# A change to a kernel

A Trainium2 kernel in Tile for eight cores. Each change is traced through the code before it is run; then its result is given, and at the end why.

## The inputs

From the reference program:

~~~python
kernel_name = 'mk_decoder_postln_d1_seqx_r8_79df36'
~~~

The reference program's inputs, by name, type and shape, before any split over the cores:

~~~text
x: bfloat16 [1, 1024, 128]
ctx_1024: bfloat16 [1, 6404, 128]
L0_attn_Wu: bfloat16 [128, 128]
L0_attn_bu: bfloat16 [128]
L0_attn_Wv: bfloat16 [128, 128]
L0_attn_bv: bfloat16 [128]
L0_attn_W1: bfloat16 [64, 64]
L0_attn_b1: bfloat16 [64]
L0_attn_W2: bfloat16 [64, 64]
L0_attn_b2: bfloat16 [64]
L0_attn_W3: bfloat16 [64, 128]
L0_attn_b3: bfloat16 [128]
L0_attn_Wo: bfloat16 [128, 128]
L0_attn_bo: bfloat16 [128]
L0_xattn_ln_l_w: bfloat16 [128]
L0_xattn_ln_l_b: bfloat16 [128]
L0_xattn_ln_c_w: bfloat16 [128]
L0_xattn_ln_c_b: bfloat16 [128]
L0_xattn_Wq: bfloat16 [128, 1024]
L0_xattn_Wkv: bfloat16 [128, 2048]
L0_xattn_Wo: bfloat16 [1024, 128]
L0_xattn_bo: bfloat16 [128]
L0_ffn_Wr: bfloat16 [8, 128]
L0_ffn_We: bfloat16 [8, 128, 128]
~~~

## The kernel

This version passes the check below.

~~~python
import math
import ml_dtypes
import numpy as np
import concourse.bass as bass
import concourse.tile as tile
from concourse import mybir
from concourse.kernels.custom_comms.mesh import tile_mesh_einops_device
BF = mybir.dt.bfloat16
F32 = mybir.dt.float32
ACT = mybir.ActivationFunctionType
ALU = mybir.AluOpType
AX = mybir.AxisListType
ENG = mybir.EngineType
C8 = ("core_a", "core_b", "hbm")
GROUPS = [list(range(8))]
EPS = 1e-5
CAP = 385
E11 = float(np.exp(11.0))
EM11 = float(np.exp(-11.0))
def input_shard_spec():
    return {
        "L0_attn_Wu": (None, C8),
        "L0_attn_bu": (C8,),
        "L0_attn_Wv": (None, C8),
        "L0_attn_bv": (C8,),
        "L0_attn_W3": (None, C8),
        "L0_attn_b3": (C8,),
        "L0_xattn_Wq": (None, C8),
        "L0_xattn_Wo": (C8, None),
    }
def _tables():
    bf = ml_dtypes.bfloat16
    L, E = 1024, 64
    pos = np.arange(L, dtype=np.float64)[:, None]
    div = np.exp(np.arange(0, E, 2, dtype=np.float64) * -(math.log(10000.0) / E))
    pe = np.zeros((L, E))
    pe[:, 0::2] = np.sin(pos * div)
    pe[:, 1::2] = np.cos(pos * div)
    peT = pe.T.astype(np.float32)
    hi = peT.astype(bf)
    lo = (peT - hi.astype(np.float32)).astype(bf)
    pe_hl = np.concatenate([hi, lo], 0)
    th = np.pi * (2 * np.arange(128) + 1) / 256.0
    r = np.arange(128)
    t = np.arange(256)
    fwd = np.concatenate([np.cos(np.outer(r, th)), -np.sin(np.outer(r, th))], 1)
    inv = np.concatenate([np.cos(np.outer(th, t)), -np.sin(np.outer(th, t))], 1) / 128.0
    eye = np.eye(128)
    cen = eye - 1.0 / 128
    up = np.triu(np.ones((128, 128)), 1)
    sel = np.tile(np.eye(16), (8, 1))
    sel2 = np.zeros((128, 12))
    sel2[:8, 0:4] = np.tile(np.eye(4), (2, 1))
    sel2[:16, 4:12] = np.tile(np.eye(8), (2, 1))
    dec = np.exp(-0.01 * (np.arange(8)[None, :] * 128 + np.arange(128)[:, None])).astype(np.float32)
    dhi = dec.astype(bf)
    dlo = (dec - dhi.astype(np.float32)).astype(bf)
    ca = np.concatenate([eye, fwd, dhi, dlo], 1).astype(np.float32).astype(bf)
    tp, tt = np.divmod(np.arange(128), 32)
    lowp = (tp[:, None] < tp[None, :]) * 1.0
    same = (tp[:, None] == tp[None, :]) * 1.0
    lowt = same * (tt[:, None] < tt[None, :])
    cb = np.concatenate([inv, cen, up, sel, sel2, lowp, same, lowt], 1).astype(np.float32).astype(bf)
    return pe_hl, ca, cb, np.tril(np.ones((8, 8)), -1).astype(np.float32).astype(bf)
def kernel(tc, ins, outs):
    nc = tc.nc
    out = outs[0]
    pe_np, ca_np, cb_np, lt_np = _tables()
    pe_d = nc.inline_tensor(pe_np, name="tab_pe")
    ca_d = nc.inline_tensor(ca_np, name="tab_ca")
    cb_d = nc.inline_tensor(cb_np, name="tab_cb")
    lt_d = nc.inline_tensor(lt_np, name="tab_lt")
    pid = nc.partition_id()
    with (
        tc.sbuf_pool(name="const", bufs=1) as cp,
        tc.sbuf_pool(name="work", bufs=1) as wp,
        tc.sbuf_pool(name="ptile", bufs=7) as pp,
        tc.sbuf_pool(name="ep", bufs=2) as ep,
        tc.psum_pool(name="psS", bufs=2) as psS,
        tc.psum_pool(name="psO", bufs=1) as psO,
        tc.psum_pool(name="psM", bufs=1) as psM,
        tc.manual_schedule(engines={ENG.PE, ENG.Activation, ENG.DVE}),
    ):
        turn = [0, False]
        def bank(dt=F32, n=512):
            turn[0] ^= 1
            t = "m" if turn[1] or turn[0] else "z"
            return psM.tile([128, n], dt, name=t, tag=t)
        def bankb():
            return bank(BF, 1024)
        def zbank():
            return psM.tile([128, 512], F32, name="z", tag="z")
        def obank():
            return psO.tile([128, 512], F32, name="oda"), psO.tile([128, 512], F32, name="odb")
        def sbank():
            return psS.tile([128, 2, 512], F32, name="S", tag="S")
        mm = nc.tensor.matmul
        V, A = nc.vector, nc.scalar
        pe = cp.tile([128, 1024], BF, name="pe")
        ca = cp.tile([128, 400], BF, name="ca")
        cb = cp.tile([128, 1180], BF, name="cb")
        lt = cp.tile([128, 8], BF, name="lt")
        x_nat = cp.tile([128, 8, 128], BF, name="x_nat")
        cx = cp.tile([128, 6, 128], BF, name="cx")
        cxe = cp.tile([128, 2, 128], BF, name="cxe")
        cxt = cp.tile([4, 128], BF, name="cxt")
        w1 = cp.tile([128, 64], BF, name="w1")
        w2 = cp.tile([128, 64], BF, name="w2")
        w3 = cp.tile([128, 16], BF, name="w3")
        b12 = cp.tile([128, 2], BF, name="b12")
        wuv = cp.tile([128, 32], BF, name="wuv")
        row = cp.tile([1, 48], BF, name="row")
        colsb = cp.tile([128, 6], BF, name="colsb")
        dec = cp.tile([128, 8], F32, name="dec")
        wo1 = cp.tile([128, 128], BF, name="wo1")
        wq = cp.tile([128, 128], BF, name="wq")
        wkv = cp.tile([128, 2, 1024], BF, name="wkv")
        wkvo = cp.tile([128, 2, 128], BF, name="wkvo")
        wo2 = cp.tile([128, 128], BF, name="wo2")
        wr_n = cp.tile([8, 128], BF, name="wr_n")
        we = cp.tile([128, 8, 128], BF, name="we")
        ctx = ins["ctx_1024"][0]
        def rowload(eng, a, n, name):
            eng.dma_start(row[0:1, a : a + n], ins[name][:].unsqueeze(0))
        def colload(eng, dst, name):
            eng.dma_start(dst, ins[name][:].unsqueeze(1))
        def dup(eng, dst, name, n):
            src = ins[name][:, :] if n > 1 else ins[name][:].unsqueeze(1)
            eng.dma_start(dst, src.unsqueeze(0).to_broadcast([2, 64, n]))
        nc.sync.dma_start(pe[:], pe_d[:, :])
        dup(nc.scalar, w1[:], "L0_attn_W1", 64)
        dup(nc.scalar, b12[:, 0:1], "L0_attn_b1", 1)
        nc.sync.dma_start(x_nat[:], ins["x"][0].rearrange("(p a) d -> p a d", a=8))
        nc.sync.dma_start(ca[:], ca_d[:, :])
        dup(nc.sync, w2[:], "L0_attn_W2", 64)
        dup(nc.gpsimd, b12[:, 1:2], "L0_attn_b2", 1)
        dup(nc.gpsimd, w3[:], "L0_attn_W3", 16)
        rowload(nc.gpsimd, 0, 16, "L0_attn_bu")
        rowload(nc.gpsimd, 16, 16, "L0_attn_bv")
        rowload(nc.gpsimd, 32, 16, "L0_attn_b3")
        nc.sync.dma_start(cx[:], ctx[bass.ds(pid * 768, 768), :].rearrange("(p j) d -> p j d", j=6))
        nc.sync.dma_start(wuv[:, 0:16], ins["L0_attn_Wu"][:, :])
        nc.sync.dma_start(wuv[:, 16:32], ins["L0_attn_Wv"][:, :])
        wkv_v = ins["L0_xattn_Wkv"][:, :].rearrange("d (g n) -> d g n", g=2)
        colload(nc.sync, colsb[:, 3:4], "L0_xattn_ln_c_w")
        colload(nc.sync, colsb[:, 4:5], "L0_xattn_ln_c_b")
        nc.sync.dma_start(wkv[:], wkv_v)
        nc.sync.dma_start(cb[:, 0:796], cb_d[:, 0:796])
        nc.sync.dma_start(wo1[:], ins["L0_attn_Wo"][:, :])
        nc.sync.dma_start(wq[:], ins["L0_xattn_Wq"][:, :])
        colload(nc.sync, colsb[:, 0:1], "L0_attn_bo")
        colload(nc.sync, colsb[:, 1:2], "L0_xattn_ln_l_w")
        colload(nc.sync, colsb[:, 2:3], "L0_xattn_ln_l_b")
        colload(nc.sync, colsb[:, 5:6], "L0_xattn_bo")
        nc.sync.dma_start(cxe[:], ctx[6144:6400, :].rearrange("(p j) d -> p j d", j=2))
        nc.sync.dma_start(cxt[:], ctx[6400:6404, :])
        nc.sync.dma_start(wkvo[:], wkv_v[:, :, bass.ds(pid * 128, 128)])
        nc.sync.dma_start(wo2[:], ins["L0_xattn_Wo"][:, :])
        nc.sync.dma_start(wr_n[:], ins["L0_ffn_Wr"][:, :])
        nc.sync.dma_start(cb[:, 796:1180], cb_d[:, 796:1180])
        nc.sync.dma_start(lt[:], lt_d[bass.ds(pid, 1), :].to_broadcast([128, 8]))
        ident = ca[:, 0:128]
        fwd = ca[:, 128:384]
        inv = cb[:, 0:512]
        cen = cb[:, 512:640]
        upm = cb[:, 640:768]
        sel = cb[:, 768:784]
        sel2 = [cb[0:8, 784:788], cb[0:16, 788:796]]
        A.preload_act_table_set("gelu_apprx_tanh_and_others")
        ones = cp.tile([128, 128], BF, name="ones")
        V.memset(ones[:], 1.0)
        w3z = cp.tile([128, 2, 16], BF, name="w3z")
        V.memset(w3z[:], 0.0)
        avg = cp.tile([128, 128], BF, name="avg")
        V.memset(avg[:], 1.0 / 128)
        epsb = cp.tile([128, 2], F32, name="epsb")
        V.memset(epsb[:, 0:1], EPS)
        V.memset(epsb[:, 1:2], EPS * EPS)
        mhalf = cp.tile([128, 16], F32, name="mhalf")
        V.memset(mhalf[:], -0.5)
        kTz = cp.tile([128, 4, 2, 128], BF, name="kTz")
        V.memset(kTz[:], 0.0)
        mone = cp.tile([128, 2], F32, name="mone")
        V.memset(mone[:], -1.0)
        econ = cp.tile([128, 2], F32, name="econ")
        V.memset(econ[:], float(np.e))
        def keep_warm(bk, n, w=2):
            for _ in range(n):
                mm(bk[:, 0 : 128 * w].rearrange("p (a b) -> p a b", a=w), ones[:], ones[:].unsqueeze(1).to_broadcast([128, w, 128]), start=True, stop=True, skip_group_check=True)
        keep_warm(bank(), 6, 4)
        def prsqrt(o, i, R, n):
            nc.gpsimd.tensor_scalar(o, i, EPS, None, op0=ALU.add)
            nc.gpsimd.tensor_tensor(o, o, mhalf[0:R, 0:n], op=ALU.pow)
        def stats(srcs, mv_):
            R = mv_.shape[0]
            sts = [ep.tile([128, 6], F32, name=f"bst{j}") for j in range(len(srcs))]
            for st, src in zip(sts, srcs):
                V.bn_stats(st[0:R, :], src)
            for j, st in enumerate(sts):
                V.bn_aggr(mv_[:, j, :], st[0:R, :])
        mvs = [wp.tile([128, 2, 2], F32, name=f"mv{h}") for h in range(3)]
        crs = [wp.tile([128, 2], F32, name=f"crs{h}") for h in range(3)]
        cns = [wp.tile([128, 2, 128], BF, name=f"cn{h}") for h in range(3)]
        cTs = [cp.tile([128, 256], BF, name=f"cT{h}") for h in range(3)]
        def cstat(h):
            stats([cx[:, 2 * h + j, :] for j in range(2)], mvs[h])
            prsqrt(crs[h][:], mvs[h][:, :, 1], 128, 2)
        def cnorm(h, eng):
            for j in range(2):
                eng.tensor_scalar(cns[h][:, j, :], cx[:, 2 * h + j, :], mvs[h][:, j, 0:1], crs[h][:, j : j + 1], op0=ALU.subtract, op1=ALU.mult)
        def ctransp(h, eng=None):
            ps = bankb()
            for j in range(2):
                nc.tensor.transpose(ps[:, j * 128 : j * 128 + 128], cns[h][:, j, :], ident)
            if eng is None:
                A.activation(cTs[h][:], ps[:, 0:256], ACT.Identity, bias=cols[:, 4:5], scale=cols[:, 3:4])
            else:
                eng.tensor_scalar(cTs[h][:], ps[:, 0:256], cols[:, 3:4], cols[:, 4:5], op0=ALU.mult, op1=ALU.add)
        kvS = [cp.tile([128, 8, 512], BF, name=f"kvS{h}") for h in range(3)]
        kvR = [cp.tile([128, 8, 512], BF, name=f"kvR{h}") for h in range(3)]
        def kv_unit(h, u, bk, eng, first=True):
            if u < 4:
                for g in range(2 if first else 0):
                    c0 = (2 * u + g) * 128
                    mm(bk[:, 256 * g : 256 * g + 256], wkv[:, 0, c0 : c0 + 128], cTs[h][:], start=True, stop=True, skip_group_check=True)
                dst = kvS[h][:, 2 * u : 2 * u + 2, 0:256]
                src = bk.rearrange("p (s c) -> p s c", s=2)
            else:
                j, q = divmod(u - 4, 2)
                if first:
                    mm(bk, cTs[h][:, 128 * j : 128 * j + 128], wkv[:, 1, q * 512 : q * 512 + 512], start=True, stop=True, skip_group_check=True)
                dst = kvS[h][:, 4 * q : 4 * q + 4, 256 + 128 * j : 384 + 128 * j]
                src = bk.rearrange("p (s c) -> p s c", s=4)
            if eng is not None:
                eng(dst, src)
        def kv_send(h):
            tile_mesh_einops_device(tc, kvR[h][:], kvS[h][:], rearrange="R p S f -> S p R f", replica_groups=GROUPS, stream=f"c{h % 2}")
        b12f = cp.tile([128, 2], F32, name="b12f")
        V.tensor_copy(b12f[:, 0:1], b12[:, 0:1])
        sc1 = sbank()
        for hf in range(2):
            hs = slice(64 * hf, 64 * hf + 64)
            mm(sc1[hs, 0, :], w1[:], pe[:, hf * 512 : hf * 512 + 512], start=True, stop=True, skip_group_check=True)
        h1 = wp.tile([128, 512], BF, name="h1")
        A.activation(h1[:], sc1[:, 0, :], ACT.Gelu_apprx_tanh, bias=b12f[:, 0:1])
        xT = cp.tile([128, 1024], BF, name="xT")
        xTv = xT[:].rearrange("d (p a) -> d a p", a=8)
        px = [bankb(), bankb()]
        pxv = [t[:, 0:512].rearrange("d (a p) -> d a p", a=4) for t in px]
        for i in range(4):
            nc.tensor.transpose(pxv[0][:, i, :], x_nat[:, i, :], ident)
        V.tensor_copy(xTv[:, 0:4, :], pxv[0])
        V.tensor_copy(b12f[:, 1:2], b12[:, 1:2])
        V.tensor_tensor(dec[:], ca[:, 384:392], ca[:, 392:400], op=ALU.add)
        for hf in range(2):
            hs = slice(64 * hf, 64 * hf + 64)
            mm(sc1[hs, 1, :], w2[hs, :], h1[hs, :], start=True, stop=True, skip_group_check=True)
        for i in range(4, 8):
            nc.tensor.transpose(pxv[1][:, i - 4, :], x_nat[:, i, :], ident)
        for hf in range(2):
            V.tensor_copy(w3z[64 * hf : 64 * hf + 64, hf, :], w3[64 * hf : 64 * hf + 64, :])
        V.tensor_copy(xTv[:, 4:8, :], pxv[1])
        cstat(0)
        h2 = wp.tile([128, 512], BF, name="h2")
        A.activation(h2[:], sc1[:, 1, :], ACT.Gelu_apprx_tanh, bias=b12f[:, 1:2])
        A.preload_act_table_set("natural_log_exp_and_others")
        oda, odb = obank()
        keep_warm(odb, 4)
        sc2 = sbank()
        ph = sc2[:, 0, 0:128].rearrange("p (a c) -> p a c", a=8)
        for tb in range(8):
            mm(ph[:, tb, :], h2[:, (tb % 4) * 128 : (tb % 4) * 128 + 128], w3z[:, tb // 4, :], start=(tb == 0), stop=False, skip_group_check=True)
        mm(ph, ones[0:1, :], row[0:1, 32:48].unsqueeze(1).to_broadcast([1, 8, 16]), start=False, stop=True, skip_group_check=True)
        hd = wp.tile([128, 8, 16], BF, name="hd")
        V.tensor_tensor(hd[:], ph, dec[:].unsqueeze(2).to_broadcast([128, 8, 16]), op=ALU.mult)
        pu = oda[:, 0:256].rearrange("p (a c) -> p a c", a=8)
        for tb in range(8):
            mm(pu[:, tb, :], xT[:, tb * 128 : tb * 128 + 128], wuv[:], start=(tb == 0), stop=False, skip_group_check=True)
        mm(pu, ones[0:1, :], row[0:1, 0:32].unsqueeze(1).to_broadcast([1, 8, 32]), start=False, stop=True, skip_group_check=True)
        vb = wp.tile([128, 8, 16], BF, name="vb")
        V.tensor_copy(vb[:], pu[:, :, 16:32])
        def spectrum(bk, src):
            pv = bk.rearrange("p (b a c) -> p b a c", b=2, a=8)
            for ri in range(2):
                mm(pv[:, ri], fwd[:, ri * 128 : ri * 128 + 128], src, start=True, stop=True, skip_group_check=True)
            return pv
        sc3 = sbank()
        pvh = spectrum(sc3[:, 0, 0:256], hd[:])
        pv = spectrum(odb[:, 0:256], vb[:])
        vri = wp.tile([128, 2, 8, 16], BF, name="vri")
        vsw = wp.tile([128, 2, 8, 16], BF, name="vsw")
        hri = wp.tile([128, 2, 8, 16], BF, name="hri")
        V.tensor_copy(vri[:], pv)
        A.copy(hri[:], pvh)
        A.activation(vsw[:, 0], pv[:, 1], ACT.Copy, scale=-1.0)
        A.copy(vsw[:, 1], pv[:, 0])
        ub = wp.tile([128, 8, 16], F32, name="ub")
        A.copy(ub[:], pu[:, :, 0:16])
        cols = cp.tile([128, 6], F32, name="cols")
        A.copy(cols[:, 3:5], colsb[:, 3:5])
        py = bank()
        pyv = py[:, 0:256].rearrange("p (b a c) -> p b a c", b=2, a=8)
        AC, VC = A.copy, V.tensor_copy
        kva, kvb_ = sbank(), sbank()
        keep_warm(kva[:, 1, :], 4)
        kbs = [oda[:], odb[:], kva[:, 0, :], kvb_[:, 0, :]]
        for k in range(8):
            for w, src in ((0, vri), (1, vsw)):
                n = 8 - k
                t = wp.tile([128, 2, 8, 16], BF, name=f"t{w}{k}")
                hb = hri[:, w, k, :].unsqueeze(1).unsqueeze(1).to_broadcast([128, 2, n, 16])
                V.tensor_tensor(t[:, :, 0:n, :], src[:, :, 0:n, :], hb, op=ALU.mult)
                mm(pyv[:, :, k:8, :], ident, t[:, :, 0:n, :], start=(k == 0 and w == 0), stop=(k == 7 and w == 1), skip_group_check=True)
            if k == 2:
                cnorm(0, V)
                ctransp(0)
        V.tensor_copy(cols[:, 0:3], colsb[:, 0:3])
        ys = wp.tile([128, 2, 8, 16], BF, name="ys")
        V.tensor_copy(ys[:], pyv)
        kv_unit(0, 0, kbs[0], AC)
        cstat(1)
        ps = bank()
        pc = ps[:, 0:128].rearrange("p (a c) -> p a c", a=8)
        for ri in range(2):
            mm(pc, inv[:, ri * 256 : ri * 256 + 128], ys[:, ri], start=(ri == 0), stop=False, skip_group_check=True)
        for ri in range(2):
            mm(pc[:, 1:8, :], inv[:, ri * 256 + 128 : ri * 256 + 256], ys[:, ri, 0:7, :], start=False, stop=(ri == 1), skip_group_check=True)
        for u in range(1, 3):
            kv_unit(0, u, kbs[u], AC)
        wm = wp.tile([128, 1], F32, name="wm")
        V.tensor_reduce(wm[:], wo1[:], axis=AX.X, op=ALU.add)
        yb = wp.tile([128, 8, 16], BF, name="yb")
        V.tensor_tensor(yb[:], pc, ub[:], op=ALU.mult)
        cstat(2)
        wqf = cp.tile([128, 128], BF, name="wqf")
        V.tensor_scalar(wqf[:], wq[:], cols[:, 1:2], 0.125, op0=ALU.mult, op1=ALU.mult)
        wmn = wp.tile([128, 128], BF, name="wmn")
        V.tensor_scalar(wmn[:], avg[:], wm[:], -1.0, op0=ALU.mult, op1=ALU.mult)
        ysend = wp.tile([16, 1024], BF, name="ysend")
        pt = bankb()
        for tb in range(8):
            nc.tensor.transpose(pt[0:16, tb * 128 : tb * 128 + 128], yb[:, tb, :], ident)
        V.tensor_copy(ysend[:, 0:512], pt[0:16, 0:512])
        V.tensor_copy(ysend[:, 512:1024], pt[0:16, 512:1024])
        for u in (3, 4):
            kv_unit(0, u, kbs[u % 4], AC)
        yT = cp.tile([128, 1024], BF, name="yT")
        tile_mesh_einops_device(tc, yT[:], ysend[:], repeat="R c n -> S (R c) n", replica_groups=GROUPS, stream="y")
        for u in range(5, 8):
            kv_unit(0, u, kbs[u % 4], AC)
        kv_send(0)
        cnorm(1, V)
        ctransp(1, V)
        ps = bank()
        mm(ps[:, 0:1], wq[:], colsb[:, 2:3], start=True, stop=True, skip_group_check=True)
        mm(ps[:, 1:2], cen, colsb[:, 0:1], start=True, stop=True, skip_group_check=True)
        mm(ps[:, 2:3], cen, colsb[:, 5:6], start=True, stop=True, skip_group_check=True)
        bcol = cp.tile([128, 3], F32, name="bcol")
        V.tensor_copy(bcol[:], ps[:, 0:3])
        V.tensor_scalar(bcol[:, 0:1], bcol[:, 0:1], 0.125, None, op0=ALU.mult)
        b_q, b_o1, b_o2 = [bcol[:, i : i + 1] for i in range(3)]
        kv_unit(1, 0, kbs[0], AC)
        kv_unit(1, 1, kbs[1], VC)
        kv_unit(1, 2, kbs[2], AC)
        kv_unit(1, 3, kbs[3], VC)
        cnorm(2, V)
        zs = cp.tile([128, 1024], F32, name="zs")
        qT = cp.tile([128, 1024], BF, name="qT")
        def zmm(dst, sl):
            mm(dst, cen, xT[:, sl], start=True, stop=False)
            mm(dst, wo1[:], yT[:, sl], start=False, stop=False)
            mm(dst, wmn[:], yT[:, sl], start=False, stop=True)
        s0 = slice(0, 256)
        pzb, pvb = bank(), bank()
        pz, pvar = pzb[:, 0:256], pvb[:, 0:256]
        zmm(pz, s0)
        sq = ep.tile([128, 256], BF, name="sq1")
        A.activation(sq[:], pz, ACT.Square, bias=b_o1)
        V.tensor_scalar(zs[:, s0], pz, b_o1, None, op0=ALU.add)
        keep_warm(oda, 4)
        zsb = ep.tile([128, 256], BF, name="zsb")
        V.tensor_copy(zsb[:], zs[:, s0])
        mm(pvar, avg[:], sq[:], start=True, stop=True)
        keep_warm(oda, 3)
        zt = sbank()
        mm(zt[:, 0, 0:256], wqf[:], zsb[:], start=True, stop=True)
        for u, bk in ((4, oda[:]), (5, odb[:]), (6, kvb_[:, 0, :])):
            kv_unit(1, u, bk, None)
        l2 = ep.tile([128, 256], F32, name="l2")
        A.activation(l2[:], pvar, ACT.Ln, bias=epsb[:, 1:2], scale=1.0 + EPS)
        A.activation(l2[:], l2[:], ACT.Exp, scale=-0.5)
        qf = ep.tile([128, 256], F32, name="qf")
        V.tensor_tensor(qf[:], zt[:, 0, 0:256], l2[:], op=ALU.mult)
        V.tensor_scalar(qT[:, s0], qf[:], b_q, None, op0=ALU.add)
        for u, bk, eng in ((4, oda[:], AC), (5, odb[:], VC), (6, kvb_[:, 0, :], AC)):
            kv_unit(1, u, bk, eng, False)
        wrT = cp.tile([128, 8], BF, name="wrT")
        vT = cp.tile([128, 128], BF, name="vT")
        Pts = [cp.tile([128, 256], BF, name=f"Pt{k}") for k in range(2)]
        kE = cp.tile([128, 256], BF, name="kE")
        vE = cp.tile([128, 2, 128], BF, name="vE")
        rTs = [cp.tile([8 * (k + 1), 128], BF, name=f"rT{k}") for k in range(2)]
        rhsX = cp.tile([128, 136], BF, name="rhsX")
        rhsA = cp.tile([128, 136], BF, name="rhsA")
        wrl = cp.tile([128, 8], BF, name="wrl")
        zown = cp.tile([128, 3, 32], F32, name="zown")
        xho = cp.tile([128, 96], BF, name="xho")
        xlo = cp.tile([128, 96], BF, name="xlo")
        xh3 = cp.tile([128, 256], BF, name="xh3")
        xl3 = cp.tile([128, 256], BF, name="xl3")
        RS = cp.tile([128, 8, 3, 32], BF, name="RS")
        Mall = cp.tile([96, 8, 8], BF, name="Mall")
        ma = cp.tile([96, 2, 8], BF, name="ma")
        def bg_kv():
            kv_unit(1, 7, bank()[:], VC)
            kv_send(1)
            ctransp(2, V)
            yield 1, 950
            for u in range(0, 8, 2):
                kv_unit(2, u, bank()[:], VC)
                kv_unit(2, u + 1, bank()[:], VC)
                yield 2, 1200
            kv_send(2)
        def rbc(ps, c, w):
            k = 0 if c == 0 else 1
            nb = 2 if c == 0 else 4
            for b in range(2):
                j = nb * w + (0 if c == 0 else 2 * (c - 1)) + b
                mm(ps[:, b * 128 : b * 128 + 128], sel2[k][:, j : j + 1].to_broadcast([8 * (k + 1), 128]), rTs[k][:], start=True, stop=True, skip_group_check=True)
        def norm1(k, chunks):
            nb = 2 * len(chunks)
            sqr = wp.tile([128, 512], BF, name="sqr")
            for n, c in enumerate(chunks):
                ps = bank()
                zmm(ps[:, 0:256], slice(256 + 256 * c, 512 + 256 * c))
                zc_ = zs[:, 256 + 256 * c : 512 + 256 * c]
                V.tensor_scalar(zc_, ps[:, 0:256], b_o1, None, op0=ALU.add)
                V.tensor_tensor(sqr[:, 256 * n : 256 * n + 256], zc_, zc_, op=ALU.mult)
                yield 1, 730
            ps = bank()
            for b in range(nb):
                mm(ps[:, b : b + 1], sqr[:, 128 * b : 128 * b + 128], avg[:, 0:1], start=True, stop=True, skip_group_check=True)
            rr = wp.tile([128, 8], F32, name="rr")
            V.tensor_scalar(rr[:, 0:nb], ps[:, 0:nb], 1.0 + EPS, EPS * EPS, op0=ALU.mult, op1=ALU.add)
            V.tensor_scalar(rr[:, nb : 2 * nb], ps[:, 0:nb], EPS, None, op0=ALU.add)
            nc.gpsimd.tensor_tensor(rr[:, 0 : 2 * nb], rr[:, 0 : 2 * nb], mhalf[:, 0 : 2 * nb], op=ALU.pow)
            yield 3, 150
            rhl = wp.tile([128, 16], BF, name="rhl")
            V.tensor_copy(rhl[:, 0 : 2 * nb], rr[:, 0 : 2 * nb])
            V.tensor_tensor(rhl[:, 2 * nb : 4 * nb], rr[:, 0 : 2 * nb], rhl[:, 0 : 2 * nb], op=ALU.subtract)
            yield 1, 200
            ps = bankb()
            nc.tensor.transpose(ps[0 : 4 * nb, 0:128], rhl[:, 0 : 4 * nb], ident)
            V.tensor_copy(rTs[k][:], ps[0 : 4 * nb, 0:128])
            yield 1, 130
        def latq(c):
            ps = bank()
            rbc(ps, c, 0)
            latr = wp.tile([128, 256], BF, name="latr")
            V.tensor_tensor(latr[:], zs[:, 256 + 256 * c : 512 + 256 * c], ps[:, 0:256], op=ALU.mult)
            yield 1, 340
            ps = bank()
            mm(ps[:, 0:256], wqf[:], latr[:], start=True, stop=True)
            V.tensor_scalar(qT[:, 256 + 256 * c : 512 + 256 * c], ps[:, 0:256], b_q, None, op0=ALU.add)
            yield 1, 400
        def tails(k):
            ps = bank()
            pst = ps[:, 0:256]
            for n, (p, h) in enumerate([(2 * k, 0), (2 * k, 1), (2 * k + 1, 0), (2 * k + 1, 1)]):
                mm(pst, kTz[:, p, h, :], qT[:, 256 * p : 256 * p + 256], start=(n == 0), stop=(n == 3), skip_group_check=True)
            yield 2, 0
            A.activation(Pts[k][:], pst, ACT.Exp)
            V.tensor_scalar(Pts[k][:], Pts[k][:], E11, EM11, op0=ALU.min, op1=ALU.max)
            yield 1, 200
        def bg_first():
            mve = wp.tile([128, 2, 2], F32, name="mve")
            mvt = wp.tile([4, 1, 2], F32, name="mvt")
            stats([cxe[:, j, :] for j in range(2)], mve)
            stats([cxt[:]], mvt)
            rse = wp.tile([128, 2], F32, name="rse")
            prsqrt(rse[:], mve[:, :, 1], 128, 2)
            rst = wp.tile([4, 1], F32, name="rst")
            prsqrt(rst[:], mvt[:, :, 1], 4, 1)
            V.memset(we[:, 0, 0:2], 0.0)
            nc.sync.dma_start(we[:], ins["L0_ffn_We"][:, :, :].rearrange("e d f -> d e f"))
            yield 1, 850
            yield from norm1(0, [0])
            cne = wp.tile([128, 2, 128], BF, name="cne")
            for j in range(2):
                V.tensor_scalar(cne[:, j, :], cxe[:, j, :], mve[:, j, 0:1], rse[:, j : j + 1], op0=ALU.subtract, op1=ALU.mult)
            cnt = wp.tile([4, 128], BF, name="cnt")
            V.tensor_scalar(cnt[:], cxt[:], mvt[:, 0, 0:1], rst[:], op0=ALU.subtract, op1=ALU.mult)
            yield 1, 450
            psb = bankb()
            for j in range(2):
                nc.tensor.transpose(psb[:, 128 * j : 128 * j + 128], cne[:, j, :], ident)
            nc.tensor.transpose(psb[:, 256:260], cnt[:], ca[0:4, 0:4])
            nc.tensor.transpose(psb[:, 264:272], wr_n[:], ca[0:8, 0:8])
            cTe = wp.tile([128, 260], BF, name="cTe")
            V.tensor_scalar(cTe[:], psb[:, 0:260], cols[:, 3:4], cols[:, 4:5], op0=ALU.mult, op1=ALU.add)
            V.tensor_copy(wrT[:], psb[:, 264:272])
            yield 1, 450
            ps = bank()
            mm(ps[:, 0:260], wkvo[:, 0, :], cTe[:], start=True, stop=True, skip_group_check=True)
            V.tensor_copy(kE[:], ps[:, 0:256])
            for p in range(4):
                for h in range(2):
                    hs = slice(64 * h, 64 * h + 64)
                    c0 = 64 * (p % 2) + 32 * h
                    V.tensor_copy(kTz[hs, p, h, c0 : c0 + 4], ps[hs, 256:260])
            yield 1, 850
            ps = bank()
            for j in range(2):
                mm(ps[:, 128 * j : 128 * j + 128], cTe[:, 128 * j : 128 * j + 128], wkvo[:, 1, :], start=True, stop=True, skip_group_check=True)
            for p in range(4):
                mm(ps[32 * p : 32 * p + 4, 256:384], cTe[:, 256:260], wkvo[:, 1, :], start=True, stop=True, skip_group_check=True)
            V.tensor_copy(vE[:], ps[:, 0:256].rearrange("p (j c) -> p j c", j=2))
            for p in range(4):
                V.tensor_copy(vT[32 * p : 32 * p + 4, :], ps[32 * p : 32 * p + 4, 256:384])
            yield 1, 800
            yield from latq(0)
            yield from tails(0)
            ps = bank()
            mm(ps[:, 0:8], cen, wrT[:], start=True, stop=True)
            V.tensor_copy(rhsX[:, 0:128], ident)
            V.tensor_copy(rhsX[:, 128:136], wrT[:])
            V.tensor_copy(rhsA[:, 0:128], cen)
            V.tensor_copy(rhsA[:, 128:136], ps[:, 0:8])
            V.tensor_tensor(wrl[:], ps[:, 0:8], rhsA[:, 128:136], op=ALU.subtract)
            yield 1, 450
            yield from norm1(1, [1, 2])
            yield from latq(1)
            yield from latq(2)
            yield from tails(1)
            nc.sync.dma_start(zown[:], zs[:].rearrange("c (p s t) -> c p s t", p=4, s=8)[:, 0:3, bass.ds(pid, 1), :].rearrange("c p s t -> c p (s t)"))
            yield 4, 0
            zo = zown[:].rearrange("c p t -> c (p t)")
            sqo = wp.tile([128, 96], BF, name="sqo")
            V.tensor_tensor(sqo[:], zo, zo, op=ALU.mult)
            yield 1, 170
            ps = bank()
            mm(ps[:, 0:96], avg[:], sqo[:], start=True, stop=True)
            lo = wp.tile([128, 96], F32, name="lo")
            yield 1, 0
            A.activation(lo[:], ps[:, 0:96], ACT.Ln, bias=epsb[:, 0:1])
            yield 1, 0
            A.activation(lo[:], lo[:], ACT.Exp, scale=-0.5)
            yield 1, 0
            V.tensor_tensor(lo[:], lo[:], zo, op=ALU.mult)
            V.tensor_scalar(xho[:], lo[:], b_o2, None, op0=ALU.add)
            V.scalar_tensor_tensor(xlo[:], lo[:], b_o2, xho[:], op0=ALU.add, op1=ALU.subtract)
            yield 1, 600
            ps = bank()
            rbc(ps, 2, 1)
            x1 = wp.tile([128, 256], F32, name="x1")
            V.tensor_tensor(x1[:], zs[:, 768:1024], ps[:, 0:256], op=ALU.mult)
            yield 1, 340
            V.tensor_scalar(xh3[:], x1[:], b_o2, None, op0=ALU.add)
            yield 1, 250
            V.scalar_tensor_tensor(xl3[:], x1[:], b_o2, xh3[:], op0=ALU.add, op1=ALU.subtract)
            yield 1, 400
        mask3 = cp.tile([128, 2, 8], BF, name="mask3")
        NQ = 256
        def einops(o, i, **kw):
            tile_mesh_einops_device(tc, o, i, replica_groups=GROUPS, stream="e", **kw)
        def proj(p, os):
            on = ep.tile([128, NQ], BF, name="on")
            ld = ep.tile([128, NQ], F32, name="ld")
            yield 1, 0
            A.activation(ld[:], os[:, 1, :], ACT.Ln)
            yield 1, 0
            A.activation(ld[:], ld[:], ACT.Exp, scale=-1.0)
            yield 1, 0
            V.tensor_tensor(on[:], os[:, 0, :], ld[:], op=ALU.mult)
            yield 1, 340
            ps = bank()
            mm(ps[:, 0:NQ], wo2[:], on[:], start=True, stop=True)
            pout = ep.tile([128, NQ], BF, name="pout")
            V.tensor_copy(pout[:], ps[:, 0:NQ])
            einops(RS[:, :, p, :], pout[:], rearrange="R c (S n) -> S c R n")
            yield 1, 340
        def route(E, T, n, lg, mk, mk1, dm, rsd, eb):
            m8 = ep.tile([T, n, 8], F32, name=f"m8{n}")
            lgv = lg[:, :, 0:8]
            E.tensor_scalar(eb, lg[:, :, 8], EPS, EPS * EPS, op0=ALU.mult, op1=ALU.add)
            for i in range(n):
                V.max(m8[:, i, :], lgv[:, i, :])
            V.tensor_tensor(mk, lgv, m8[:, :, 1:2].to_broadcast([T, n, 8]), op=ALU.is_ge)
            E.tensor_tensor(dm, m8[:, :, 1], m8[:, :, 0], op=ALU.subtract)
            V.tensor_tensor(mk1, lgv, m8[:, :, 0:1].to_broadcast([T, n, 8]), op=ALU.is_ge)
            E.tensor_tensor(dm, dm, rsd, op=ALU.mult)
        def weights(E, T, n, wt, kp, mk1, dm, t1, u1):
            E.tensor_tensor(wt, mk1, u1.unsqueeze(2).to_broadcast([T, n, 8]), op=ALU.mult)
            E.tensor_tensor(kp, kp, t1.unsqueeze(2).to_broadcast([T, n, 8]), op=ALU.mult)
            E.tensor_tensor(wt, wt, dm.unsqueeze(2).to_broadcast([T, n, 8]), op=ALU.add)
            E.tensor_tensor(wt, wt, kp, op=ALU.mult)
        def ffn_own():
            G, T = nc.gpsimd, 96
            turn[1] = True
            ps = bank()
            mm(ps[:, 0:T], ident, xho[:], start=True, stop=False)
            mm(ps[:, 0:T], ident, xlo[:], start=False, stop=False)
            for r in range(8):
                mm(ps[:, 0:T], cen, RS[:, r, :, :].rearrange("c p t -> c (p t)"), start=False, stop=(r == 7))
            zh = wp.tile([128, T], BF, name="zho")
            zl = wp.tile([128, T], BF, name="zlo")
            sq = wp.tile([128, T], BF, name="sqo2")
            V.tensor_copy(zh[:], ps[:, 0:T])
            V.tensor_tensor(zl[:], ps[:, 0:T], zh[:], op=ALU.subtract)
            V.tensor_tensor(sq[:], zh[:], zh[:], op=ALU.mult)
            yield 1, 450
            zb = zbank()
            zv = zb[0:T, 0:137].rearrange("p (a f) -> p a f", a=1)
            mm(zb[0:T, 0:136], zh[:], rhsX[:], start=True, stop=False, skip_group_check=True)
            mm(zb[0:T, 0:136], zl[:], rhsX[:], start=False, stop=False, skip_group_check=True)
            mm(zb[0:T, 136:137], sq[:], avg[:, 0:1], start=False, stop=True, skip_group_check=True)
            lg = wp.tile([T, 1, 9], F32, name="lgo")
            V.tensor_copy(lg[:], zv[:, :, 128:137])
            rsd = wp.tile([T, 1], F32, name="rsdo")
            eb = wp.tile([T, 1], F32, name="ebo")
            dm = wp.tile([T, 1], F32, name="dmo")
            mk = wp.tile([T, 1, 8], BF, name="mko")
            mk1 = wp.tile([T, 1, 8], F32, name="mk1o")
            prsqrt(rsd[:], lg[:, :, 8], T, 1)
            route(G, T, 1, lg, mk[:], mk1[:], dm[:], rsd[:], eb[:])
            einops(Mall[:].rearrange("p s e -> p (s e)"), mk[:, 0, :], repeat="R p e -> S p (R e)")
            yield 2, 400
            t1 = wp.tile([T, 1], F32, name="t1o")
            u1 = wp.tile([T, 1], F32, name="u1o")
            G.tensor_tensor(dm[:], econ[0:T, 0:1], dm[:], op=ALU.pow)
            G.tensor_scalar(t1[:], dm[:], 1.0, None, op0=ALU.add)
            G.tensor_scalar(u1[:], dm[:], -1.0, 1.0, op0=ALU.mult, op1=ALU.add)
            G.tensor_tensor(t1[:], t1[:], mone[0:T, 0:1], op=ALU.pow)
            yield 2, 0
            ml = wp.tile([T, 8, 8], BF, name="ml")
            V.tensor_tensor(ml[:], Mall[:], lt[0:T, :].unsqueeze(2).to_broadcast([T, 8, 8]), op=ALU.mult)
            with nc.allow_low_precision(reason="counts up to 8"):
                for k, src in ((0, Mall), (1, ml)):
                    V.tensor_reduce(ma[:, k, :], src[:].rearrange("p s e -> p e s"), axis=AX.X, op=ALU.add)
            yield 1, 350
            pp_ = zb[0:T, 288:296]
            mm(pp_, cb[0:T, 796 : 796 + T], ma[:, 0, :], start=False, stop=False, skip_group_check=True)
            mm(pp_, cb[0:T, 924 : 924 + T], ma[:, 1, :], start=False, stop=False, skip_group_check=True)
            mm(pp_, cb[0:T, 1052 : 1052 + T], mk[:, 0, :], start=False, stop=True, skip_group_check=True)
            kp = wp.tile([T, 1, 8], F32, name="kpo")
            V.scalar_tensor_tensor(kp[:, 0, :], pp_, float(CAP) - 0.5, mk[:, 0, :], op0=ALU.is_lt, op1=ALU.mult)
            wt = wp.tile([T, 1, 8], F32, name="wto")
            weights(G, T, 1, wt[:], kp[:], mk1[:], dm[:], t1[:], u1[:])
            yield 2, 100
            prs = []
            for g in range(2):
                pr = wp.tile([T, 4, 128], BF, name=f"pro{g}")
                ps = bank()
                mm(ps[0:T, :], zh[:], we[:, g * 4 : g * 4 + 4, :].rearrange("d e f -> d (e f)"), start=True, stop=True)
                V.tensor_tensor(pr[:], ps[0:T, :].rearrange("p (e f) -> p e f", e=4), wt[:, 0, 4 * g : 4 * g + 4].unsqueeze(2).to_broadcast([T, 4, 128]), op=ALU.mult)
                prs.append(pr)
                yield 1, 620
            for g in range(2):
                for e in range(4):
                    mm(zb[0:T, 0:128], ca[0:T, 0:T], prs[g][:, e, :], start=False, stop=(g == 1 and e == 3), skip_group_check=True)
            yield 1, 0
            mv2 = wp.tile([T, 1, 2], F32, name="mv2o")
            rs3 = wp.tile([T, 1], F32, name="rs3o")
            stats([zb[0:T, 0:128]], mv2)
            G.tensor_tensor(rs3[:], mv2[:, :, 1], eb[:], op=ALU.add)
            G.tensor_tensor(rs3[:], rs3[:], mhalf[0:T, 0:1], op=ALU.pow)
            yield 2, 300
            ob = wp.tile([T, 128], BF, name="obo")
            oall = wp.tile([T, 8, 128], BF, name="oall")
            V.tensor_scalar(ob[:], zb[0:T, 0:128], mv2[:, 0, 0:1], rs3[:], op0=ALU.subtract, op1=ALU.mult)
            einops(oall[:].rearrange("p s f -> p (s f)"), ob[:], repeat="R p f -> S p (R f)")
            ov = out[0, 0:768, :].rearrange("(p s t) f -> p t s f", p=3, s=8)
            for p in range(3):
                nc.sync.dma_start(ov[p], oall[32 * p : 32 * p + 32, :, :])
            yield 1, 260
        def last_pass(os):
            tss = [slice(i * 128, i * 128 + 128) for i in range(2)]
            Sa, Sb = sbank(), sbank()
            keep_warm(Sa[:, 1, :], 8)
            on = ep.tile([128, NQ], BF, name="on")
            V.tensor_tensor(on[:], os[0][:], os[1][:], op=ALU.mult)
            pout = ep.tile([128, NQ], BF, name="pout")
            rs = ep.tile([128, NQ], BF, name="rs")
            a16 = ep.tile([16, NQ], BF, name="a16")
            at = ep.tile([128, NQ], BF, name="at")
            pw = obank()
            for t, ts, eng in zip(pw, tss, (A.copy, V.tensor_copy)):
                mm(t[:, 0:128], wo2[:], on[:, ts], start=True, stop=True)
                eng(pout[:, ts], t[:, 0:128])
            einops(rs[:], pout[:], rearrange="R (S a) n -> S (R a) n")
            zi = [zbank(), bank()]
            pps = [z[:, 288:296] for z in zi]
            for z, pp_, ts in zip(zi, pps, tss):
                mm(z[:, 0:136], xh3[:, ts], rhsX[:], start=True, stop=False, skip_group_check=True)
                mm(z[:, 0:136], xl3[:, ts], rhsX[:], start=False, stop=False, skip_group_check=True)
                mm(pp_, ones[0:96, :], ma[:, 0, :], start=False, stop=False, skip_group_check=True)
            zts = [Sa[:, 0, 0:NQ], Sb[:, 0, 0:NQ]]
            for zt_ in zts:
                mm(zt_, ident, xh3[:], start=True, stop=False)
                mm(zt_, ident, xl3[:], start=False, stop=False)
            keep_warm(Sa[:, 1, :], 6)
            pw = obank()
            for t, ts, eng in zip(pw, tss, (A.copy, V.tensor_copy)):
                mm(t[0:16, 0:128], sel, rs[:, ts], start=True, stop=True)
                eng(a16[:, ts], t[0:16, 0:128])
            einops(at[:], a16[:], repeat="R c n -> S (R c) n")
            keep_warm(Sa[:, 1, :], 10)
            for zt_ in zts:
                mm(zt_, cen, at[:], start=False, stop=True)
            zh = ep.tile([128, NQ], BF, name="zh")
            sq = ep.tile([128, NQ], BF, name="sq2")
            A.activation(sq[:], zts[0], ACT.Square)
            V.tensor_copy(zh[:], zts[1])
            for z, ts in zip(zi, tss):
                mm(z[:, 0:136], at[:, ts], rhsA[:], start=False, stop=False, skip_group_check=True)
                mm(z[:, 128:136], at[:, ts], wrl[:], start=False, stop=True, skip_group_check=True)
            px = list(obank())
            keep_warm(px[0], 2)
            for z, ts in zip(zi, tss):
                mm(z[:, 136:137], sq[:, ts], avg[:, 0:1], start=False, stop=True, skip_group_check=True)
            px += [sbank()[:, 0, :], sbank()[:, 0, :]]
            for k in range(4):
                mm(px[k][:, 0:512], zh[:, tss[k // 2]], we[:, 4 * (k % 2) : 4 * (k % 2) + 4, :].rearrange("d e f -> d (e f)"), start=True, stop=True)
            lg = ep.tile([128, 2, 9], F32, name="lg")
            for i in range(2):
                V.tensor_copy(lg[:, i, :], zi[i][:, 128:137])
            rsd = ep.tile([128, 2], F32, name="rsd")
            eb = ep.tile([128, 2], F32, name="eb")
            A.activation(rsd[:], lg[:, :, 8], ACT.Ln, bias=epsb[:, 0:1])
            A.activation(rsd[:], rsd[:], ACT.Exp, scale=-0.5)
            dm = ep.tile([128, 2], F32, name="dm")
            mk1 = ep.tile([128, 2, 8], F32, name="mk1")
            route(V, 128, 2, lg, mask3[:], mk1[:], dm[:], rsd[:], eb[:])
            A.activation(dm[:], dm[:], ACT.Exp)
            mm(pps[0], upm, mask3[:, 0, :], start=False, stop=True, skip_group_check=True)
            mm(pps[1], upm, mask3[:, 1, :], start=False, stop=False, skip_group_check=True)
            mm(pps[1], ones[:], mask3[:, 0, :], start=False, stop=True, skip_group_check=True)
            t1 = ep.tile([128, 2], F32, name="t1")
            u1 = ep.tile([128, 2], F32, name="u1")
            wt = ep.tile([128, 2, 8], F32, name="wt")
            kp = ep.tile([128, 2, 8], F32, name="kp")
            V.tensor_scalar(t1[:], dm[:], 1.0, None, op0=ALU.add)
            V.tensor_scalar(u1[:], dm[:], -1.0, 1.0, op0=ALU.mult, op1=ALU.add)
            for i in range(2):
                V.scalar_tensor_tensor(kp[:, i, :], pps[i], float(CAP) - 0.5, mask3[:, i, :], op0=ALU.is_lt, op1=ALU.mult)
            V.reciprocal(t1[:], t1[:])
            weights(V, 128, 2, wt[:], kp[:], mk1[:], dm[:], t1[:], u1[:])
            prs = [ep.tile([128, 4, 128], BF, name=f"pr{k}") for k in range(4)]
            for e in range(4):
                A.activation(prs[3][:, e, :], px[3][:, 128 * e : 128 * e + 128], ACT.Copy, scale=wt[:, 1, 4 + e : 5 + e])
            mv2 = [ep.tile([128, 1, 2], F32, name=f"mv2{i}") for i in range(2)]
            rs3 = ep.tile([128, 2], F32, name="rs3")
            ob = ep.tile([128, 2, 128], BF, name="ob")
            def prod(k):
                i, g = divmod(k, 2)
                if k < 3:
                    V.tensor_tensor(prs[k][:], px[k][:, 0:512].rearrange("p (e f) -> p e f", e=4), wt[:, i, 4 * g : 4 * g + 4].unsqueeze(2).to_broadcast([128, 4, 128]), op=ALU.mult)
                for e in range(4):
                    mm(zi[i][:, 0:128], ident, prs[k][:, e, :], start=False, stop=(k in (1, 2) and e == 3), skip_group_check=True)
            def norm3(i):
                stats([zi[i][:, 0:128]], mv2[i])
                A.activation(rs3[:, i : i + 1], mv2[i][:, 0, 1:2], ACT.Ln, bias=eb[:, i : i + 1])
                A.activation(rs3[:, i : i + 1], rs3[:, i : i + 1], ACT.Exp, scale=-0.5)
            def store(i):
                V.tensor_scalar(ob[:, i, :], zi[i][:, 0:128], mv2[i][:, 0, 0:1], rs3[:, i : i + 1], op0=ALU.subtract, op1=ALU.mult)
                nc.sync.dma_start(out[0, 768 + 128 * i : 896 + 128 * i, :], ob[:, i, :])
            prod(0)
            prod(1)
            prod(3)
            prod(2)
            norm3(0)
            norm3(1)
            store(0)
            store(1)
        def ktile(s):
            if s >= 48:
                return kE[:, 128 * (s - 48) : 128 * (s - 48) + 128], vE[:, s - 48, :]
            h, t = divmod(s, 16)
            r, j = divmod(t, 2)
            return kvR[h][:, r, 128 * j : 128 * j + 128], kvR[h][:, r, 256 + 128 * j : 384 + 128 * j]
        def qk(i):
            p, b = divmod(i, 25)
            S = psS.tile([128, 2, 2, NQ], F32, name="S", tag="S")
            for j in range(2):
                kt = ktile(b * 2 + j)[0]
                for c in range(2):
                    for h in range(2):
                        hs = slice(64 * h, 64 * h + 64)
                        mm(S[64 * c : 64 * c + 64, h, j, :], kt[hs, 64 * c : 64 * c + 64], qT[hs, p * NQ : p * NQ + NQ], start=True, stop=True, skip_group_check=True)
            return S
        ods = {0: None}
        def av(i):
            p, b = divmod(i, 25)
            if b == 0:
                ods[p] = [t[:].rearrange("p (o n) -> p o n", o=2) for t in obank()]
            od, P = ods[p], Ps.pop(i)
            for j in range(2):
                s = b * 2 + j
                vt = ktile(s)[1]
                for oi in range(2):
                    if oi == 1 and i in Ds and j == 0:
                        continue
                    for rh in range(2):
                        rs_ = slice(64 * rh, 64 * rh + 64)
                        for h in range(2):
                            w = vt[rs_, 64 * h : 64 * h + 64] if oi == 0 else ones[rs_, 0:64]
                            x_ = Ds[i][rs_, h, :] if oi == 1 and i in Ds else P[rs_, h, j, :]
                            mm(od[rh][64 * h : 64 * h + 64, oi, :], w, x_, start=(s == 0 and oi == 0), stop=(s == 49 and (rh == 1 or p > 0)), skip_group_check=True)
            if b == (24 if p == 0 else 20):
                for oi in range(2):
                    for h in range(2):
                        t0 = 64 * (p % 2) + 32 * h
                        ts = slice(t0, t0 + 4)
                        w = vT[ts, 64 * h : 64 * h + 64] if oi == 0 else ones[ts, 0:64]
                        mm(od[0][64 * h : 64 * h + 64, oi, :], w, Pts[p // 2][ts, :], start=False, stop=(p == 0), skip_group_check=True)
        def evac(p):
            od = ods[p]
            o1 = ep.tile([128, 2, NQ], F32, name="o1")
            os = ep.tile([128, 2, NQ], F32, name="os")
            if p < 3:
                V.tensor_copy(o1[:], od[1])
                V.tensor_tensor(os[:], od[0], o1[:], op=ALU.add)
                return os
            ld = ep.tile([128, NQ], F32, name="ld")
            A.copy(o1[:, 1], od[1][:, 1])
            V.tensor_tensor(os[:, 1], od[0][:, 1], o1[:, 1], op=ALU.add)
            V.tensor_copy(o1[:, 0], od[0][:, 0])
            V.tensor_tensor(os[:, 0], od[1][:, 0], o1[:, 0], op=ALU.add)
            A.activation(ld[:], os[:, 1, :], ACT.Ln)
            A.activation(ld[:], ld[:], ACT.Exp, scale=-1.0)
            return os[:, 0, :], ld
        N, LAG = 100, 3
        Ss = {0: qk(0), 1: qk(1)}
        Ps = {}
        bgs = [[bg_kv(), 0, None], [bg_first(), 1, None]]
        pending = []
        nxt = 0
        hold = False
        credit = [0]
        def av_next():
            k = pending.pop(0)
            av(k)
            if k % 25 == 24:
                p = k // 25
                return p, evac(p)
            return None
        Ds = {}
        def work(i):
            credit[0] = min(credit[0] + 620, 900)
            for b in list(bgs):
                while credit[0] > 0 and b[1] <= i:
                    try:
                        w, c = next(b[0])
                        b[1] = i + w
                        credit[0] -= c
                    except StopIteration:
                        bgs.remove(b)
                        if b[2]:
                            bgs.append([b[2](), i + 3, None])
                        break
            return credit[0] < 340
        for i in range(N):
            P = pp.tile([128, 2, 2, NQ], BF, name="P")
            A.activation(P[:], Ss.pop(i)[:], ACT.Exp)
            V.tensor_scalar(P[:], P[:], E11, EM11, op0=ALU.min, op1=ALU.max)
            Ps[i] = P
            if i + 2 < N:
                Ss[i + 2] = qk(i + 2)
            busy = work(i)
            if i < 98 and (not busy or (i % 2 == 0 and i < 96)):
                Ds[i] = pp.tile([128, 2, NQ], BF, name="Pd")
                if not busy:
                    credit[0] -= 340
                (nc.gpsimd if busy else V).tensor_tensor(Ds[i][:], P[:, :, 0, :], P[:, :, 1, :], op=ALU.add)
            while nxt <= i - (LAG if i < 90 else 2 if i < 95 else 1):
                pending.append(nxt)
                nxt += 1
            if hold:
                hold = False
            else:
                for _ in range(2):
                    if pending:
                        done = av_next()
                        if done:
                            bgs.append([proj(*done), i + 2, ffn_own if done[0] == 2 else None])
                            credit[0] -= 1200
                            hold = True
                            break
        pending += range(nxt, N)
        while pending:
            done = av_next()
        while bgs:
            for _ in bgs.pop(0)[0]:
                pass
        last_pass(done[1])
~~~

## The check

Each version is built for the chip and then run in the instruction-level simulator with its race detector on. The run must end, and the outputs must be finite and agree with the reference within bounds. A version can fail by a data race, a semaphore race, a deadlock, NaN or inf, wrong values, a read of memory that it has not written, or a refusal by the build. The simulator fills memory that was never written with NaN and refuses most reads of bytes that still belong to an earlier tile. Tile gives a tile its slot at its first write; tiles of one tag take their slots in the order in which the code first writes them, while other ready work may be reordered; a deadlock over slots is found when the kernel is built.

## Change 1, to the kernel above

~~~diff
--- before.py
+++ after.py
@@ -233,6 +233,7 @@
                 src = bk.rearrange("p (s c) -> p s c", s=4)
             if eng is not None:
                 eng(dst, src)
+        sent = [0]
         def kv_send(h):
             tile_mesh_einops_device(tc, kvR[h][:], kvS[h][:], rearrange="R p S f -> S p R f", replica_groups=GROUPS, stream=f"c{h % 2}")
         b12f = cp.tile([128, 2], F32, name="b12f")
@@ -566,7 +567,8 @@
         def proj(p, os):
             on = ep.tile([128, NQ], BF, name="on")
             ld = ep.tile([128, NQ], F32, name="ld")
-            yield 1, 0
+            if p < 2:
+                yield 1, 0
             A.activation(ld[:], os[:, 1, :], ACT.Ln)
             yield 1, 0
             A.activation(ld[:], ld[:], ACT.Exp, scale=-1.0)
@@ -624,14 +626,13 @@
             prsqrt(rsd[:], lg[:, :, 8], T, 1)
             route(G, T, 1, lg, mk[:], mk1[:], dm[:], rsd[:], eb[:])
             einops(Mall[:].rearrange("p s e -> p (s e)"), mk[:, 0, :], repeat="R p e -> S p (R e)")
-            yield 2, 400
             t1 = wp.tile([T, 1], F32, name="t1o")
             u1 = wp.tile([T, 1], F32, name="u1o")
             G.tensor_tensor(dm[:], econ[0:T, 0:1], dm[:], op=ALU.pow)
             G.tensor_scalar(t1[:], dm[:], 1.0, None, op0=ALU.add)
             G.tensor_scalar(u1[:], dm[:], -1.0, 1.0, op0=ALU.mult, op1=ALU.add)
             G.tensor_tensor(t1[:], t1[:], mone[0:T, 0:1], op=ALU.pow)
-            yield 2, 0
+            yield 3, 400
             ml = wp.tile([T, 8, 8], BF, name="ml")
             V.tensor_tensor(ml[:], Mall[:], lt[0:T, :].unsqueeze(2).to_broadcast([T, 8, 8]), op=ALU.mult)
             with nc.allow_low_precision(reason="counts up to 8"):
@@ -654,7 +655,7 @@
                 mm(ps[0:T, :], zh[:], we[:, g * 4 : g * 4 + 4, :].rearrange("d e f -> d (e f)"), start=True, stop=True)
                 V.tensor_tensor(pr[:], ps[0:T, :].rearrange("p (e f) -> p e f", e=4), wt[:, 0, 4 * g : 4 * g + 4].unsqueeze(2).to_broadcast([T, 4, 128]), op=ALU.mult)
                 prs.append(pr)
-                yield 1, 620
+                yield 2 - g, 620
             for g in range(2):
                 for e in range(4):
                     mm(zb[0:T, 0:128], ca[0:T, 0:T], prs[g][:, e, :], start=False, stop=(g == 1 and e == 3), skip_group_check=True)
@@ -846,7 +847,7 @@
             return None
         Ds = {}
         def work(i):
-            credit[0] = min(credit[0] + 620, 900)
+            credit[0] = min(credit[0] + (560 if i < 50 else 620), 900)
             for b in list(bgs):
                 while credit[0] > 0 and b[1] <= i:
                     try:
@@ -854,6 +855,8 @@
                         b[1] = i + w
                         credit[0] -= c
                     except StopIteration:
+                        if b[2] is None and i < 20:
+                            sent[0] = i
                         bgs.remove(b)
                         if b[2]:
                             bgs.append([b[2](), i + 3, None])
@@ -867,11 +870,12 @@
             if i + 2 < N:
                 Ss[i + 2] = qk(i + 2)
             busy = work(i)
-            if i < 98 and (not busy or (i % 2 == 0 and i < 96)):
+            pool = i < 50 and i >= sent[0] + 4 and i % 4 != 3 or busy and i % 2 == 0 and 50 <= i < 96
+            if i < 98 and (pool or not busy):
                 Ds[i] = pp.tile([128, 2, NQ], BF, name="Pd")
-                if not busy:
+                if not pool:
                     credit[0] -= 340
-                (nc.gpsimd if busy else V).tensor_tensor(Ds[i][:], P[:, :, 0, :], P[:, :, 1, :], op=ALU.add)
+                (nc.gpsimd if pool else V).tensor_tensor(Ds[i][:], P[:, :, 0, :], P[:, :, 1, :], op=ALU.add)
             while nxt <= i - (LAG if i < 90 else 2 if i < 95 else 1):
                 pending.append(nxt)
                 nxt += 1
~~~

### Trace

1. The diff, hunk by hunk.
 - `sent = [0]`: a Python counter only.
 - `proj`: the first `yield 1, 0` remains only for `p < 2`. No buffer changes.
 - `ffn_own`: `yield 2, 400` is removed and `yield 2, 0` becomes `yield 3, 400`. This affects when the Pool pow chain and the reads of `Mall` are emitted.
 - `ffn_own`: `yield 1, 620` becomes `yield 2 - g, 620`. This affects the PSUM tags `m`/`z`.
 - `work`: the refill is 560 for i < 50, so every background step may be emitted at another trip.
 - `work`: `sent[0] = i` is set when a generator without a successor ends before i = 20.
 - Main loop: the condition and engine for `Pd` (tag `Pd`, 7 slots) change, and `credit[0] -= 340` is charged only when the add is not on Pool.

2. The engine of the `Pd` add. It reads `P[:, :, 0, :]` and `P[:, :, 1, :]` and writes `Ds[i]`, all bf16 in SBUF. The Trainium skill's GPSIMD page bars PSUM and lists elementwise work as slow but possible, so the operands are legal. `av(i)` tests `i in Ds` after the add has been emitted: the LAG is 3, or at least 1 at the end. The dictionary is therefore settled before its reader. Closed.

3. `sent` is defined before `work` and mutated in place, so the closure sees it. Precedence in `pool` gives two arms, one for i < 50 and one for 50 <= i < 96. Closed.

4. Does the smaller refill move a producer behind its consumer? Each trip emits `Ss[i + 2] = qk(i + 2)` before `busy = work(i)`. The background generators write data that `qk` reads, and only emission order makes such a write a predecessor. Deadlines:
 - `kvR[2]` is read from b = 16, so `qk(16)` at i = 14.
 - `kE` is read at s = 48, so `qk(24)` at i = 22.
 - `qT[:, 256:512]` is read from p = 1, so `qk(25)` at i = 23.
 
 A write must be emitted by `work(13)`, `work(21)` and `work(22)` respectively.

5. Credit by hand, new version, `bg_kv` first. Its costs are 950 once, then 1200 four times with w = 2.
 - i=0: 560 − 950 = −390, next at 1.
 - i=1: 170 − 1200 = −1030, next at 3.
 - i=2: −470.
 - i=3: 90 − 1200 = −1110, next at 5.
 - i=4: −550, Pool add, no charge.
 - i=5: 10 − 1200 = −1190, next at 7.
 - i=6: −630. i=7: −70.
 - i=8: 490 − 1200 = −710, next at 10.
 - i=9: −150.
 - i=10: 410. `kv_send(2)` is emitted, the generator ends and `sent[0] = 10`.
 
 `bg_first` could not run earlier, because `bg_kv` is ahead in the list and left the credit at or below zero on each trip. `kv_send(2)` at 10 precedes `qk(16)` at 14. That deadline holds.

6. `bg_first` from i = 10, still with credit 410. Its costs in order are 850; 730; 150 with w = 3; 200; 130; 450; 450; 850; 800; then `latq(0)` with 340 and 400. A step with w = 1 cannot run twice in a trip, since `b[1] = i + w`.
 - i=10: 410 − 850 = −440.
 - i=11: 120 − 730 = −610.
 - i=12: −50, nothing.
 - i=13: 510 − 150 = 360, next at 16. Not busy; 13 < 14, so the add is on Vector: 20.
 - i=14: 580, Pool add, no charge.
 - i=15: capped at 900; 15 % 4 = 3, Vector: 560.
 - i=16: 900 − 200 = 700, Pool.
 - i=17: 900 − 130 = 770, `rTs[0]` written.
 - i=18: 900 − 450 = 450, `cne` and `cnt`.
 - i=19: 900 − 450 = 450, `cTe`; Vector add: 110.
 - i=20: 670 − 850 = −180, `kE` and `kTz` written.
 - i=21: 380 − 800 = −420, `vE` and `vT` written.
 - i=22: 140 − 340 = −200, first part of `latq(0)`.
 - i=23: 360 − 400 = −40, second part of `latq(0)`.
 
 `kE` at 20 precedes `qk(24)` at 22, so that deadline holds.

7. Which part writes `qT`? The first part ends at `yield 1, 340`, after `V.tensor_tensor(latr[:], ...)`. The write `V.tensor_scalar(qT[:, 256 + 256 * c : 512 + 256 * c], ...)` stands between `yield 1, 340` and `yield 1, 400`, so it is emitted by the second part, in `work(23)`. But `qk(25)` is emitted earlier in the same trip, as i + 2 = 25 and p = 1. It reads `qT[hs, p * NQ : p * NQ + NQ]`, columns 256 to 511. The deadline is missed by one trip.

8. Is the arithmetic sound against the kernel that passes? With refill 620 and the old charge, `bg_kv` ends at i = 9 and `bg_first` starts there:
 - i=9: 450 − 850 = −400.
 - i=10: 220 − 730 = −510.
 - i=11: 110 − 150 = −40, next at 14.
 - i=12 and 13: Vector charges leave 240, then 520.
 - i=14: 900 − 200 − 340 = 360.
 - i=15: 900 − 130 − 340 = 430.
 - i=16: 900 − 450 − 340 = 110.
 - i=17: 730 − 450 = 280.
 - i=18: 900 − 850 = 50.
 - i=19: 670 − 800 = −130.
 - i=20: 490 − 340 = 150, first part of `latq(0)`.
 - i=21: 770 − 400 = 370, `qT` written.
 
 There the write precedes `qk(25)` by two trips. The same rules thus meet the deadline in the passing kernel and miss it after the change.

9. Does any other line write those bytes? `qT` is one tile of the `const` pool. Before the loop only `V.tensor_scalar(qT[:, s0], qf[:], b_q, ...)` writes it, with `s0 = slice(0, 256)`. No memset covers the rest. Dependency tracking gives `qk(25)` no writer to wait for; the later write becomes a successor of the read instead. PE and DVE are listed in `manual_schedule`, and reordering could not turn a traced earlier read into a reader of the later write. The read meets never-written bytes on every schedule.

10. Effect: the matmuls of `qk(25)` stream the simulator's NaN fill into `S`, and Exp would carry it on. `qk(26)` at i = 24 follows the write and is sound.

11. Remaining places. `latq(1)` is due before `qk(50)` at i = 48, about 25 trips later, and `latq(2)` before i = 73; neither is tight. `Pts[0]` is first read by `av(24)`, at about i = 27. After `latq(0)` at 23, the `tails(0)` step with w = 2 runs at 24 and `Pts[0]` is written at 26, just in time. The merged yield in `ffn_own` still separates `einops(Mall...)` from its readers in program order. `yield 2 - g` gives 2 then 1, both positive.

12. Weighing: the certain fault is `qk(25)` reading `qT[:, 256:512]` before any write to it. It is a read of never-written memory. NaN is its consequence, and could be the form in which it is reported. No race arises at that access, because no earlier writer exists. The forecast is failure by reading unwritten bytes.

Verdict before the run: it reads memory that it has not written, or goes out of bounds (chance of passing: 4 in 100).

### Result

The version read memory that it had not written, or went out of bounds.

~~~text
concourse.bass_interp.WorkerFailure: Worker process crashed during simulation: 1 (exit code 1), 2 (exit code 1), 3 (exit code 1), 4 (exit code 1), 5 (exit code 1), 6 (exit code 1), 7 (exit code 1), 8 (exit code 1)
Worker 1 raised RuntimeError: Attempt to read data for sbuf tensor qT_471 (id: 97) accessed memory that's uninitialized
(The other workers' errors are in this exception's `raised`, and on stderr.)
~~~

## Trying a fix

Step 7 found this fault: `qT_471` (id 97) is the tile `qT`, columns 256:512, read by `qk(25)` in trip 23 before `latq(0)` writes them. One `bg_first` wait between trips 16 and 22 must go; dropping the one after `rTs` keeps the change whole.

~~~diff
--- before.py
+++ after.py
@@ -454,5 +454,5 @@
             nc.tensor.transpose(ps[0 : 4 * nb, 0:128], rhl[:, 0 : 4 * nb], ident)
             V.tensor_copy(rTs[k][:], ps[0 : 4 * nb, 0:128])
-            yield 1, 130
+            yield 0, 130
         def latq(c):
             ps = bank()
~~~

Trip 17 now emits `rTs[0]`, then `cne`, leaving 320. `cTe` follows at 18, `kE` at 19 with 50 left, `vE` at 20, and `latq(0)` at 21 and 22. `qT` is thus written before `qk(25)`, with one trip spare. `Pts[0]` comes at 25, before `av(24)` at 27. The second `norm1` shares trip 35 with `proj`, but no bank stays open across a yield there. A hidden later fault is the remaining risk. Chance of passing: 88 in 100.

The patched version passed the check.

The run passes, which confirms that with `yield 0, 130` the columns of `qT` are written before they are read; it was not run on a chip. The patch cures the order and gives up one trip between `rTs` and the next part, in both calls of `norm1`. "must go" is too strong: by the same count, `yield 2, 150` for `yield 3, 150` also writes at 22. "with one trip spare" is wrong: by step 4 the write is due by `work(22)`, and trip 22 is that last trip, one before the read, so none is spare. The credits and trip numbers come from the code alone.

## Why change 1 failed

A read traced before its writer gets no wait for it; the code gives the order, and the run confirms the unwritten read. What protected these lines before the change was only the pace of `work`: no statement ties `latq(0)` to `qk(25)`. A chip would be harmed: nothing in the code makes the matmul wait, so it takes whatever bytes lie there (not run).

The trace in hindsight. The forecast was right. Steps 6 and 7 decided it: the recount gives the same credits, with 360 − 400 = −40 at i = 23 and the reader earlier in the same trip. Step 8's old schedule, write at 21, also recounts. Step 10 is false where it says that the matmuls "stream the simulator's NaN fill into `S`": the run stopped at the read, which settles step 12's doubt whether NaN would be the reported form. Step 11's "neither is tight" for `latq(1)` and `latq(2)` was stated without a credit count. The patched version passed, and no second fault showed.

To carry over. When a change retunes the budget that paces background emission, recount the trip in which each producer is emitted against the trip in which its first reader is emitted, including the order of the two calls inside one trip.
